# Completion semaphores for the normalised-input spill to DRAM split by batch parity, with the store, reload and buffer-reuse waits rewritten to match

A Trainium2 kernel in raw Bass, reviewed for correctness before it was run.

## The reference

~~~python
import numpy as np
import jax
import jax.numpy as jnp
def _softmax(x, axis=-1):
    return jax.nn.softmax(x, axis=axis)
def _gelu(x):
    return jax.nn.gelu(x, approximate=True)
def _silu(x):
    return jax.nn.silu(x)
def _sigmoid(x):
    return jax.nn.sigmoid(x)
def _layernorm(x, axis=-1, eps=1e-05):
    m = jnp.mean(x, axis=axis, keepdims=True)
    v = jnp.var(x, axis=axis, keepdims=True)
    return (x - m) / jnp.sqrt(v + eps)
def _scatter_add(tgt, idx, src, axis=0):
    return tgt.at[idx].add(src)
def _segment_sum(src, seg, n):
    return jax.ops.segment_sum(src, seg, n)
kernel_name = 'mk_prb_d1_jaxref_r8_7be27f'
def setup_inputs(seed: int=0):
    np.random.seed(seed)
    _w = jnp.asarray
    def _L0_attn_setup():
        import jax, jax.numpy as jnp
        import numpy as np
        N, L, D_IN, H, HD, D_OUT = (4, 256, 128, 16, 64, 128)
        DIM = H * HD
        key = jax.random.key(seed)
        ks = jax.random.split(key, 5)
        s_in = 1.0 / np.sqrt(D_IN)
        s_d = 1.0 / np.sqrt(DIM)
        return {'data': jax.random.normal(ks[0], (N, L, D_IN), jnp.float32), 'W_qkv': jax.random.uniform(ks[1], (D_IN, 3 * DIM), jnp.float32, -s_in, s_in), 'b_qkv': jax.random.uniform(ks[2], (3 * DIM,), jnp.float32, -s_in, s_in), 'W_out': jax.random.uniform(ks[3], (DIM, D_OUT), jnp.float32, -s_d, s_d), 'b_out': jax.random.uniform(ks[4], (D_OUT,), jnp.float32, -s_d, s_d)}
    _L0_attn_in = _L0_attn_setup()
    def _L0_ffn_setup():
        import jax, jax.numpy as jnp
        import numpy as np
        from jax import lax
        T, B, I, M, O = (32, 64, 128, 128, 128)
        def _xavier(key, shape):
            fan_out, fan_in = shape
            limit = float(np.sqrt(6.0 / (fan_in + fan_out)))
            return jax.random.uniform(key, shape, jnp.float32, -limit, limit)
        key = jax.random.key(seed)
        ks = jax.random.split(key, 9)
        x = jax.random.normal(ks[0], (T, B, I), jnp.float32)
        return {'x': x, 'wf': _xavier(ks[1], (M, I)), 'uf': _xavier(ks[2], (M, M)), 'bf': jnp.zeros((M,), jnp.float32), 'wi': _xavier(ks[3], (M, I)), 'ui': _xavier(ks[4], (M, M)), 'bi': jnp.zeros((M,), jnp.float32), 'wc': _xavier(ks[5], (M, I)), 'uc': _xavier(ks[6], (M, M)), 'bc': jnp.zeros((M,), jnp.float32), 'wo': _xavier(ks[7], (O, I)), 'uo': _xavier(ks[8], (O, M)), 'bo': jnp.zeros((O,), jnp.float32), 'in_c': jnp.zeros((M,), jnp.float32)}
    _L0_ffn_in = _L0_ffn_setup()
    _d = {'L0_attn_data': _L0_attn_in['data'], 'L0_attn_W_qkv': _L0_attn_in['W_qkv'], 'L0_attn_b_qkv': _L0_attn_in['b_qkv'], 'L0_attn_W_out': _L0_attn_in['W_out'], 'L0_attn_b_out': _L0_attn_in['b_out'], 'L0_ffn_wf': _L0_ffn_in['wf'], 'L0_ffn_uf': _L0_ffn_in['uf'], 'L0_ffn_bf': _L0_ffn_in['bf'], 'L0_ffn_wi': _L0_ffn_in['wi'], 'L0_ffn_ui': _L0_ffn_in['ui'], 'L0_ffn_bi': _L0_ffn_in['bi'], 'L0_ffn_wc': _L0_ffn_in['wc'], 'L0_ffn_uc': _L0_ffn_in['uc'], 'L0_ffn_bc': _L0_ffn_in['bc'], 'L0_ffn_wo': _L0_ffn_in['wo'], 'L0_ffn_uo': _L0_ffn_in['uo'], 'L0_ffn_bo': _L0_ffn_in['bo'], 'L0_ffn_in_c': _L0_ffn_in['in_c']}
    _x0 = _d['L0_attn_data']
    _d['L0_attn_data'] = jax.random.normal(jax.random.fold_in(jax.random.key(seed), 1), (8, 512, 128), dtype=_x0.dtype)
    del _x0
    return _d
def reference(L0_attn_data, L0_attn_W_qkv, L0_attn_b_qkv, L0_attn_W_out, L0_attn_b_out, L0_ffn_wf, L0_ffn_uf, L0_ffn_bf, L0_ffn_wi, L0_ffn_ui, L0_ffn_bi, L0_ffn_wc, L0_ffn_uc, L0_ffn_bc, L0_ffn_wo, L0_ffn_uo, L0_ffn_bo, L0_ffn_in_c):
    def _L0_attn_ref(data, W_qkv, b_qkv, W_out, b_out):
        import jax, jax.numpy as jnp
        import numpy as np
        N, L, D_IN, H, HD, D_OUT = (4, 256, 128, 16, 64, 128)
        DIM = H * HD
        n, l = (data.shape[0], data.shape[1])
        qkv = data @ W_qkv + b_qkv
        q = qkv[:, :, :DIM].reshape(n, l, H, HD)
        k = qkv[:, :, DIM:2 * DIM].reshape(n, l, H, HD)
        v = qkv[:, :, 2 * DIM:].reshape(n, l, H, HD)
        scores = jnp.einsum('nqhd,nkhd->nhqk', q, k)
        attention = jax.nn.softmax(scores / jnp.sqrt(jnp.float32(HD)), axis=3)
        out = jnp.einsum('nhql,nlhd->nqhd', attention, v).reshape(n, l, DIM)
        return out @ W_out + b_out
    def _L0_ffn_ref(x, wf, uf, bf, wi, ui, bi, wc, uc, bc, wo, uo, bo, in_c):
        import jax, jax.numpy as jnp
        import numpy as np
        from jax import lax
        T, B, I, M, O = (32, 64, 128, 128, 128)
        def _xavier(key, shape):
            fan_out, fan_in = shape
            limit = float(np.sqrt(6.0 / (fan_in + fan_out)))
            return jax.random.uniform(key, shape, jnp.float32, -limit, limit)
        batch = x.shape[1]
        c0 = jnp.broadcast_to(in_c, (batch, in_c.shape[0]))
        def step(c, xt):
            ft = jax.nn.sigmoid(xt @ wf.T + c @ uf.T + bf)
            it = jax.nn.sigmoid(xt @ wi.T + c @ ui.T + bi)
            gt = jnp.tanh(xt @ wc.T + c @ uc.T + bc)
            c = ft * c + it * gt
            return (c, None)
        c_final, _ = lax.scan(step, c0, x)
        h = jnp.tanh(jnp.einsum('tbi,oi->tbo', x, wo) + c_final @ uo.T + bo)
        return h
    x = L0_attn_data
    xn = _layernorm(x, axis=-1)
    x = x + _L0_attn_ref(xn, L0_attn_W_qkv, L0_attn_b_qkv, L0_attn_W_out, L0_attn_b_out) + _L0_ffn_ref(xn, L0_ffn_wf, L0_ffn_uf, L0_ffn_bf, L0_ffn_wi, L0_ffn_ui, L0_ffn_bi, L0_ffn_wc, L0_ffn_uc, L0_ffn_bc, L0_ffn_wo, L0_ffn_uo, L0_ffn_bo, L0_ffn_in_c)
    return x
_drawn_inputs = setup_inputs
def setup_inputs(seed=0):
    import zlib
    import numpy as np
    out = dict(_drawn_inputs(seed))
    spreads = {'L0_ffn_bf': (0.0, 0.736),
     'L0_ffn_bi': (0.0, 0.698),
     'L0_ffn_bc': (0.0, 0.1),
     'L0_ffn_bo': (0.0, 0.1),
     'L0_ffn_in_c': (0.0, 0.8)}
    factors = {'L0_attn_W_qkv': 3.775, 'L0_attn_b_out': 3.666}
    for name, (base, spread) in spreads.items():
        noise = np.random.default_rng([zlib.crc32(name.encode()), seed]).standard_normal(out[name].shape)
        drawn = base * np.exp(spread * noise) if base else spread * noise
        out[name] = jnp.asarray(drawn.astype(out[name].dtype))
    for name, factor in factors.items():
        out[name] = (out[name] * factor).astype(out[name].dtype)
    return out
~~~

## The kernel before

This version failed with a semaphore race:

~~~text
SemaphoreRace: Activation (I-1420) waits for semaphore $184 d_store >= 32, which can be met by SP (I-75) (incremented it to 16), SP (I-76) (incremented it to 32) and also by SP (I-103) (incremented it to 48), SP (I-104) (incremented it to 64): on hardware the wait may pass after either.
~~~

Parts that the change does not touch are left out, as marked.

~~~python
import concourse.bass as bass
from concourse import mybir
from contextlib import ExitStack
def build_block(nc, data, W_qkv, b_qkv, W_out, b_out, wf, uf, bf, wi, ui, bi, wc, uc, bc, wo, uo, bo, in_c, out):
    f32 = mybir.dt.float32
    f32r = mybir.dt.float32r
    ALU = mybir.AluOpType
    ACT = mybir.ActivationFunctionType
    AX = mybir.AxisListType
    P = 128
    N, L, D = data.shape
    DIM = W_qkv.shape[1] // 3
    PAIRS = DIM // P
    HD = P // 2
    TB = L // P
    SCALE = float(HD) ** -0.5
    EPS = 1e-5
    HALVES = 2
    STRETCHES = PAIRS // 2
    BIASES = 3 * PAIRS + 6
    B_V, B_OUT, B_F, B_I, B_C, B_O, IN_C = 2 * PAIRS, 3 * PAIRS, 25, 26, 27, 28, 29
    OWN = [slice(0, HD), slice(HD, P)]
    AUX = [slice(0, 1), slice(HD, HD + 1)]
# ... lines 24 to 29 left out
    with ctx:
        def sb(name, shape, dt=f32):
            return ctx.enter_context(nc.sbuf_tensor(name, shape, dt))
        def sem(name):
            return ctx.enter_context(nc.semaphore(name))
# ... lines 35 to 40 left out
        XH = sb("XH", [P, 2, L], f32r)
        XL = sb("XL", [P, 2, L], f32r)
        WH = sb("WH", [P, 3 * DIM], f32r)
        WL = sb("WL", [P, 3 * DIM], f32r)
        WO = sb("WO", [P, PAIRS, D])
        WOH = sb("WOH", [P, PAIRS, D], f32r)
        WOL = sb("WOL", [P, PAIRS, D], f32r)
        VALL = sb("VALL", [P, TB, DIM])
        XSH = sb("XSH", [P, L], f32r)
        XSL = sb("XSL", [P, L], f32r)
        QH = sb("QH", [P, 4, L], f32r)
        QL = sb("QL", [P, 4, L], f32r)
        KH = sb("KH", [P, 4, L], f32r)
        KL = sb("KL", [P, 4, L], f32r)
        MROW = sb("MROW", [P, 2, 2, L], f32r)
        ONEROW = sb("ONEROW", [P, P], f32r)
        PSUMK = sb("PSUMK", [P, 2, 2, L])
        R16 = sb("R16", [P, L // 32])
        RD = sb("RD", [P, 2, L])
        SD = sb("SD", [P, L])
        R4 = sb("R4", [P, L // 32])
        RX = sb("RX", [P, 2, L // 32])
        U = sb("U", [P, 4, L])
        AH = sb("AH", [P, PAIRS, L], f32r)
        AL = sb("AL", [P, PAIRS, L], f32r)
        OT = sb("OT", [P, L])
        TG = sb("TG", [P, L])
        RES = sb("RES", [P, TB, D])
        XN = sb("XN", [P, 3, TB, D])
        state = sb("state", [P, L])
        tg = sb("tg", [P, L])
        gwH = sb("gwH", [P, 8, P], f32r)
        gwL = sb("gwL", [P, 8, P], f32r)
        DH = sb("DH", [P, L], f32r)
        DL = sb("DL", [P, L], f32r)
        NM = sb("NM", [P, 2, 32])
        TT = sb("TT", [P, 2, 32])
        epst = sb("epst", [P, 1])
        spare = sb("spare", [P, 2])
        stats = sb("stats", [P, N, TB, 6])
        std = sb("std", [P, N, TB])
        mv = sb("mv", [P, N, TB, 2])
        rstd = sb("rstd", [P, N, TB])
        def blocks_of(tile):
            return tile.rearrange("p (b d) -> p b d", d=D)
        x_later = [blocks_of(OT[:, :]), blocks_of(TG[:, :])]
        def x_raw(n):
            if n < 3:
                return XN[:, n, :, :]
            return (blocks_of(OT[:, :]), blocks_of(TG[:, :]), RES[:, :, :], blocks_of(U[:, 2, :]),
                    blocks_of(U[:, 3, :]))[n - 3]
        x_store = nc.dram_tensor("x_store", [N, 2, P, L], f32, kind="Internal").ap()
        W_raw = probs[:, 0, :, :, :].rearrange("p a b l -> p (a b l)")[:, 0:3 * DIM]
        w_raw = probs[:, 1, 0, 0:2, :].rearrange("p b (w i) -> p (b w) i", w=4)
        brow = probs[0:32, 1, 0, 2, 0:P]
        gw_half = [probs[:, 1, 1, k, :].rearrange("p (w m) -> p w m", m=P) for k in range(2)]
        turned = TG[:, :]
        resid = RES[:, :, :].rearrange("p b (a c) -> p (b a) c", c=32)
        early = state[:, :].rearrange("p (a c) -> p a c", c=32)
        st = ctx.enter_context(nc.psum_tensor("st", [P, 2, 2, L], f32))
        mx = ctx.enter_context(nc.psum_tensor("mx", [P, 2, L], f32))
        pv = ctx.enter_context(nc.psum_tensor("pv", [P, L], f32))
        misc = ctx.enter_context(nc.psum_tensor("misc", [P, L], f32))
        first_v = [pv[:, :], misc[:, :], pv[:, :], misc[:, :]]
        first_q = [st[:, 0, 0, :], st[:, 1, 0, :], pv[:, :], st[:, 0, 0, :]]
        first_k = [st[:, 0, 1, :], st[:, 1, 1, :], misc[:, :], st[:, 0, 1, :]]
        folded = st[:, 0, 0, 0:1]
        q_banks, k_banks = [st[:, 0, 0, :], st[:, 1, 0, :]], [st[:, 0, 1, :], st[:, 1, 1, :]]
        value_banks = [pv[:, :], misc[:, :]]
        GATES = (1, 0, 2)
        gate_banks = [misc[:, :], mx[:, 0, :], mx[:, 1, :]]
        def x_bank(n):
            return pv[:, :] if n else mx[:, 0, :]
        w_banks = [pv[:, :], misc[:, :]]
        passed_sp = sem("passed_sp")
        ld_x0 = sem("ld_x0")
        ld_b, ld_w, ld_wo = sem("ld_b"), sem("ld_w"), sem("ld_wo")
        ld_x = [sem("ld_x12"), sem("ld_x34"), sem("ld_x57")]
        ld_W = [sem("ld_Wq"), sem("ld_Wk"), sem("ld_Wv")]
        id0, id1, ones_set, pads_set, pads_nm, eps_set = sem("id0"), sem("id1"), sem("ones_set"), sem("pads_set"), sem("pads_nm"), sem("eps_set")
        bias_tr, bias_col, bias_half, bias_fold, bias_fin = (sem("bias_tr"), sem("bias_col"), sem("bias_half"),
                                                             sem("bias_fold"), sem("bias_fin"))
        gw_tr, gw_raw, gw_hi, gw_lo = sem("gw_tr"), sem("gw_raw"), sem("gw_hi"), sem("gw_lo")
        bn_part, bn_done, std_done, rstd_done, xn_done, xt_done, xh_done, xl_done = (
            sem("bn_part"), sem("bn_done"), sem("std_done"), sem("rstd_done"), sem("xn_done"), sem("xt_done"),
            sem("xh_done"), sem("xl_done"))
        wh_done, wl_done = sem("wh_done"), [sem("wl_q"), sem("wl_k"), sem("wl_v")]
        v_half, p_half = sem("v_half"), sem("p_half")
        state_done, state_hi, state_lo, gate_done, t_done, ab_done, h_done, ht_done = (
            sem("state_done"), sem("state_hi"), sem("state_lo"), sem("gate_done"), sem("t_done"), sem("ab_done"),
            sem("h_done"), sem("ht_done"))
        q_done, k_done, v_done, den_done, o_done, tr_done = (
            sem("q_done"), sem("k_done"), sem("v_done"), sem("den_done"), sem("o_done"), sem("tr_done"))
        st_done, mx_done, pv_done = sem("st_done"), sem("mx_done"), sem("pv_done")
        v_evac, q_hi, k_hi, exp_done, pv_evac, o_evac = (
            sem("v_evac"), sem("q_hi"), sem("k_hi"), sem("exp_done"),
            sem("pv_evac"), sem("o_evac"))
        q_lo, k_lo, red_done, tt_done, den_used, r16_done, rd_done, out_done = (
            sem("q_lo"), sem("k_lo"), sem("red_done"), sem("tt_done"), sem("den_used"), sem("r16_done"),
            sem("rd_done"), sem("out_done"))
        sum_part, sum_done, norm_done, last_norm = sem("sum_part"), sem("sum_done"), sem("norm_done"), sem("last_norm")
        d_m, d_r = [sem("d_m_even"), sem("d_m_odd")], sem("d_r")
        out_turned = sem("out_turned")
        wo_hi, wo_lo, ah_done, al_done = sem("wo_hi"), sem("wo_lo"), sem("ah_done"), sem("al_done")
        ld_again = sem("ld_again")
        d_store, d_last, d_first = sem("d_store"), sem("d_last"), sem("d_first")
        early_in, early_turned, early_done, early_out = sem("early_in"), sem("early_turned"), sem("early_done"), sem("early_out")
        four_done, four_turned, four_inverted = sem("four_done"), sem("four_turned"), sem("four_inverted")
        d_xs, d_res, out_rows = sem("d_xs"), sem("d_res"), sem("out_rows")
        def wait(eng, s, value):
            if not (isinstance(value, int) and value <= 0):
                eng.wait_ge(s, value)
        def fours(n, j):
            return STRETCHES * n + j + 1
        def joined(s):
            return U[:, s % 4, :]
        def placed(n, s):
            return (STRETCHES * n + s // 2 + 1) * 64
        def cell_step(n, j):
            return STRETCHES * n + j if isinstance(n, int) and n < 2 else N
        def batches(eng, step):
            step(0, True, False)
            step(1, False, False)
            with eng.Fori(2, N - 1) as n:
                step(n, False, False)
            step(N - 1, False, True)
        STANDARDISED = {(0, 0): 2, (2, 0): 3, (2, 1): 4, (3, 0): 5, (3, 1): 6, (4, 0): 7}
        block = ctx.enter_context(nc.Block())
        @block.sync
        def _(sp):
            sp.dma_start(XN[:, 0, :, :], data_t[:, 0, :, :]).then_inc(ld_x0, 16)
            for i in range(2):
                sp.dma_start(W_raw[:, i * DIM:(i + 1) * DIM], W_qkv[:, i * DIM:(i + 1) * DIM]).then_inc(ld_W[i], 16)
            sp.dma_start(XN[:, 1:3, :, :], data_t[:, 1:3, :, :]).then_inc(ld_x[0], 16)
            sp.dma_start(W_raw[:, 2 * DIM:3 * DIM], W_qkv[:, 2 * DIM:3 * DIM]).then_inc(ld_W[2], 16)
            for i, w in enumerate((wf, wi, wc, wo, uf, ui, uc, uo)):
                sp.dma_start(w_raw[:, i, :], w).then_inc(ld_w, 16)
            sp.dma_start(WO[:, :, :], Wo_v).then_inc(ld_wo, 16)
            for n in range(3, N):
                sp.dma_start(x_raw(n), data_t[:, n, :, :]).then_inc(ld_x[1 if n < 5 else 2], 16)
            def store_x(n):
                sp.wait_ge(xl_done, n + 1)
                sp.dma_start(x_store[n, 0, :, :], XH[:, n % 2, :].bitcast(f32)).then_inc(d_store, 16)
                sp.dma_start(x_store[n, 1, :, :], XL[:, n % 2, :].bitcast(f32)).then_inc(d_store, 16)
            def load_x(n, hi, lo, landed):
                sp.wait_ge(d_store, 32 * (n + 1) if isinstance(n, int) else 32 * N)
                sp.dma_start(hi.bitcast(f32), x_store[n, 0, :, :]).then_inc(landed, 16)
                sp.dma_start(lo.bitcast(f32), x_store[n, 1, :, :]).then_inc(landed, 16)
            def spread_divisors(n, j):
                sp.wait_ge(four_inverted, fours(n, j) - 1)
                sp.sem_inc(passed_sp, 1)
                for a in range(2):
                    for to, of, count in ((0, 0, 32), (32, 0, 64), (96, 32, 32)):
                        sp.dma_start(RX[to:to + count, a, :],
                                     R4[HD * a + of:HD * a + of + count, :]).then_inc(d_r, 16)
            def place_max(t, s):
                sp.wait_ge(tt_done, t + 1)
                wait(sp, st_done, 4 * t - 8 - 4 * (s % 2))
                sp.sem_inc(passed_sp, 1)
                to = MROW[0:HD + 1:HD, s // 2 % 2, s % 2, :].bitcast(f32).rearrange("p (b g i) -> p b g i", b=TB, g=4)
                for g in range(4):
                    of = 32 * g
                    sp.dma_start(to[:, :, g, :], TT[of:of + 2 * TB, s % 2, :]).then_inc(d_m[s % 2], 16)
            sp.wait_ge(xl_done, 1)
            sp.dma_start(XSH[:, :].bitcast(f32), XH[:, 0, :].bitcast(f32)).then_inc(d_xs, 16)
            sp.dma_start(XSL[:, :].bitcast(f32), XL[:, 0, :].bitcast(f32)).then_inc(d_xs, 16)
            store_x(0)
            sp.wait_ge(pads_set, 4)
            place_max(0, 0)
            place_max(1, 1)
            def step(n, first, last):
                for j in range(STRETCHES):
                    if cell_step(n, j) == 3:
                        for i in range(2):
                            sp.wait_ge(xn_done, TB * (4 + i))
                            sp.dma_start(x_later[i], data_t[:, 6 + i, :, :]).then_inc(ld_again, 16)
                    if 0 < cell_step(n, j) < N:
                        store_x(cell_step(n, j))
                    if not (first and j == 0):
                        spread_divisors(n, j)
                    if j == 0 and cell_step(n, j) == N:
                        sp.wait_ge(state_done, N + 1)
                        if last:
                            load_x(0, XH[:, 1, :], XL[:, 1, :], d_first)
                        load_x(n - 1, XH[:, 0, :], XL[:, 0, :], d_last)
                    if cell_step(n, j) == 4:
                        sp.wait_ge(xn_done, TB * 6)
                    if j == 0 and not first:
                        for g in range(4):
                            sp.dma_start(resid[32 * g:32 * g + 32, :, :], data_g[n - 1, g, :, :, :]).then_inc(d_res, 16)
                    if not (last and j == 3):
                        place_max(8 * n + 2 * j + 2, 2 * j + 2)
                    if last and j == 0:
                        for g in range(4):
                            sp.dma_start(early[32 * g:32 * g + 32, :, :], out_g[0, g, :, :, :]).then_inc(early_in, 16)
                    if last and j == 1:
                        sp.wait_ge(early_done, 1)
                        for g in range(4):
                            sp.dma_start(out_g[0, g, :, :, :], early[32 * g:32 * g + 32, :, :]).then_inc(early_out, 16)
                    if j == 1 and not last:
                        sp.wait_ge(v_done, 8 * n + 8)
                        sp.wait_ge(q_done, 8 * n + 8)
                        sp.wait_ge(k_done, 8 * n + 8)
                        sp.sem_inc(passed_sp, 1)
                        load_x(n + 1, XSH[:, :], XSL[:, :], d_xs)
                    if not (last and j == 3):
                        place_max(8 * n + 2 * j + 3, 2 * j + 3)
                    if j == 2 and not first:
                        sp.wait_ge(out_done, n)
                        sp.sem_inc(passed_sp, 1)
                        for g in range(4):
                            sp.dma_start(out_g[n - 1, g, :, :, :], resid[32 * g:32 * g + 32, :, :]).then_inc(out_rows, 16)
                    if j == 3 and not first:
                        sp.wait_ge(out_rows, 64 * n)
                        sp.sem_inc(passed_sp, 1)
            batches(sp, step)
            sp.dma_start(RES[:, :, :], data_t[:, N - 1, :, :]).then_inc(d_res, 16)
            sp.wait_ge(out_done, N)
            sp.dma_start(out_t[:, N - 1, :, :], RES[:, :, :]).then_inc(out_rows, 16)
            sp.wait_ge(out_rows, 64 * (N - 1) + 16)
            sp.wait_ge(early_out, 64)
        @block.gpsimd
        def _(pool):
            nc.gpsimd.memset(ident[:, :], 0.0).then_inc(id0, 1)
            pool.wait_ge(id0, 1)
            nc.gpsimd.affine_select(out=ident[:, :], in_=ident[:, :], compare_op=ALU.not_equal, fill=1.0, base=0,
                                    pattern=[[-1, P]], channel_multiplier=1).then_inc(id1, 1)
            nc.gpsimd.memset(ones[:, :], 1.0).then_inc(ones_set, 1)
            pool.wait_ge(ones_set, 1)
            nc.gpsimd.memset(MROW[:, :, :].bitcast(f32), 0.0).then_inc(pads_set, 1)
            nc.gpsimd.memset(ONEROW[:, :].bitcast(f32), 0.0).then_inc(pads_set, 1)
            pool.wait_ge(pads_set, 2)
            nc.gpsimd.memset(NM[:, :, :], 0.0).then_inc(pads_nm, 1)
            for h in range(2):
                nc.gpsimd.memset(ONEROW[AUX[h], :].bitcast(f32), 1.0).then_inc(pads_set, 1)
                pool.wait_ge(pads_set, 3 + h)
            def lo_weights(i):
                pool.wait_ge(wh_done, i + 1)
                nc.gpsimd.tensor_tensor(WL[:, i * DIM:(i + 1) * DIM], W_raw[:, i * DIM:(i + 1) * DIM],
                                        WH[:, i * DIM:(i + 1) * DIM], ALU.subtract).then_inc(wl_done[i], 1)
            def standardise(n):
                pool.wait_ge(rstd_done, 2 if n < 3 else 3)
                wait(pool, xt_done, n - 2)
                if n >= 6:
                    pool.wait_ge(ld_again, 16 * (n - 5))
                source = x_raw(n) if n < 6 else x_later[n - 6]
                for b in range(TB):
                    nc.gpsimd.tensor_scalar(XN[:, n % 3, b, :], source[:, b, :], mv[:, n, b, 0:1], rstd[:, n, b:b + 1],
                                            ALU.subtract, ALU.mult).then_inc(xn_done, 1)
            def lo_gates(k):
                pool.wait_ge(gw_raw, k + 1)
                pool.wait_ge(gw_hi, k + 1)
                nc.gpsimd.tensor_tensor(gwL[:, 4 * k:4 * k + 4, :], gw_half[k], gwH[:, 4 * k:4 * k + 4, :],
                                        ALU.subtract).then_inc(gw_lo, 1)
            lo_weights(0)
            lo_weights(2)
            standardise(1)
            for k in range(2):
                lo_gates(k)
            def normalise(t, s):
                pool.wait_ge(rd_done, t + 1)
                pool.wait_ge(pv_evac, t + 1)
                nc.gpsimd.tensor_tensor(joined(s), joined(s), RD[:, s % 2, :], ALU.mult).then_inc(norm_done, 1)
            def lo_out(t, s):
                pool.wait_ge(ah_done, t + 1)
                nc.gpsimd.tensor_tensor(AL[:, s % PAIRS, :], joined(s), AH[:, s % PAIRS, :],
                                        ALU.subtract).then_inc(al_done, 1)
            def first_sum(n, j, t, s):
                pool.wait_ge(exp_done, 4 * t + 2)
                wait(pool, four_done, fours(n, j) - 1)
                e = probs[:, s % 2, :, :, :]
                nc.gpsimd.tensor_tensor(PSUMK[:, s % 2, :, :], e[:, :, 0, :], e[:, :, 1, :], ALU.add).then_inc(sum_part, 1)
            def second_sum(t, s):
                pool.wait_ge(exp_done, 4 * t + 3)
                pool.wait_ge(sum_part, 2 * t + 1)
                nc.gpsimd.tensor_tensor(PSUMK[:, s % 2, :, :], PSUMK[:, s % 2, :, :], probs[:, s % 2, :, 2, :],
                                        ALU.add).then_inc(sum_part, 1)
            def third_sum(t, s):
                pool.wait_ge(exp_done, 4 * t + 4)
                pool.wait_ge(sum_part, 2 * t + 2)
                nc.gpsimd.tensor_tensor(PSUMK[:, s % 2, :, :], PSUMK[:, s % 2, :, :], probs[:, s % 2, :, 3, :],
                                        ALU.add).then_inc(sum_done, 1)
            def step(n, first, last):
                for j in range(STRETCHES):
                    s, t = 2 * j, 8 * n + 2 * j
                    for k in range(2):
                        first_sum(n, j, t + k, s + k)
                        second_sum(t + k, s + k)
                        third_sum(t + k, s + k)
                        due = STANDARDISED.get((cell_step(n, j), k))
                        if due:
                            standardise(due)
                    if last and j == 3:
                        normalise(t, s)
                    elif not (first and j == 0):
                        normalise(t - 2, s - 2)
                        normalise(t - 1, s - 1)
                        lo_out(t - 2, s - 2)
                        lo_out(t - 1, s - 1)
                    if first and j == 0:
                        pool.wait_ge(wo_hi, 1)
                        nc.gpsimd.tensor_tensor(WOL[:, :, :], WO[:, :, :], WOH[:, :, :], ALU.subtract).then_inc(wo_lo, 1)
            batches(pool, step)
        @block.scalar
        def _(act):
            act.dma_start(brow[0:3 * PAIRS, :], b_qkv.rearrange("(c r) -> c r", r=P)).then_inc(ld_b, 16)
            for i, v in enumerate((b_out, bf, bi, bc, bo, in_c)):
                act.dma_start(brow[B_OUT + i:B_OUT + i + 1, :], v.rearrange("(a r) -> a r", a=1)).then_inc(ld_b, 16)
            act.wait_ge(eps_set, 1)
            nc.scalar.activation(spare[:, 0:1], epst[:, :], ACT.Sqrt)
            def deviation(n0, n1):
                act.wait_ge(bn_done, TB * n1)
                nc.scalar.activation(std[:, n0:n1, :], mv[:, n0:n1, :, 1], ACT.Sqrt, bias=epst[:, :]).then_inc(std_done, 1)
            def hi_x(n):
                act.wait_ge(xt_done, n + 1)
                if n >= 2:
                    act.wait_ge(d_store, 32 * (n - 1))
                    act.wait_ge(state_done, n)
                nc.scalar.copy(XH[:, n % 2, :], x_bank(n)).then_inc(xh_done, 1)
            def hi_weights(i):
                act.wait_ge(ld_W[i], 16)
                nc.scalar.copy(WH[:, i * DIM:(i + 1) * DIM], W_raw[:, i * DIM:(i + 1) * DIM]).then_inc(wh_done, 1)
            def tanh_gate(r, k):
                g = GATES[k]
                act.wait_ge(gate_done, 3 * r + k + 1)
                if g == 2:
                    act.wait_ge(state_done, r + 1)
                nc.scalar.activation(tg[:, :] if g == 2 else gate_banks[k], gate_banks[k], ACT.Tanh,
                                     bias=bcol[:, B_C:B_C + 1] if g == 2 else bhalf[:, g:g + 1],
                                     scale=1.0 if g == 2 else 0.5).then_inc(t_done, 1)
            def hi_state(r):
                act.wait_ge(state_done, r + 1)
                nc.scalar.copy(DH[:, :], state[:, :]).then_inc(state_hi, 1)
            def tanh_h(count, out=OT):
                act.wait_ge(h_done, count)
                nc.scalar.activation(out[:, :], misc[:, :], ACT.Tanh, bias=bcol[:, B_O:B_O + 1]).then_inc(ht_done, 1)
            def hi_q(t, s, source):
                act.wait_ge(q_done, t + 1)
                wait(act, st_done, 4 * t - 12)
                nc.scalar.activation(QH[:, s % 4, :], source, ACT.Identity,
                                     bias=bcol[:, s % PAIRS:s % PAIRS + 1]).then_inc(q_hi, 1)
            def hi_k(t, s, source):
                act.wait_ge(k_done, t + 1)
                wait(act, st_done, 4 * t - 12)
                nc.scalar.activation(KH[:, s % 4, :], source, ACT.Identity,
                                     bias=bcol[:, PAIRS + s % PAIRS:PAIRS + s % PAIRS + 1]).then_inc(k_hi, 1)
            def evac_v(projected, half, tb, source):
                act.wait_ge(v_done, projected)
                nc.scalar.copy(VALL[:, tb, half * L:(half + 1) * L], source).then_inc(v_evac, 1)
            def evac_pv(t, s):
                act.wait_ge(pv_done, t + 1)
                wait(act, al_done, t - 3)
                if isinstance(t, int) and t == 2:
                    act.wait_ge(bn_done, TB * N)
                nc.scalar.copy(joined(s), value_banks[s % 2]).then_inc(pv_evac, 1)
            def hi_out(n, t, s):
                act.wait_ge(norm_done, t + 1)
                if s == 0:
                    wait(act, o_done, n)
                nc.scalar.copy(AH[:, s % PAIRS, :], joined(s)).then_inc(ah_done, 1)
            def exps(t, s, u):
                act.wait_ge(st_done, 4 * t + u + 1)
                if u == 0:
                    wait(act, pv_done, t - 1)
                    wait(act, sum_done, t - 1)
                nc.scalar.activation(probs[:, s % 2, :, u, :], st[:, u % 2, :, :], ACT.Exp,
                                     scale=SCALE).then_inc(exp_done, 1)
            def hi_gates(k):
                act.wait_ge(gw_tr, k + 1)
                nc.scalar.mul(gw_half[k], w_banks[k].rearrange("p (w m) -> p w m", m=P),
                              0.5 if k else 1.0).then_inc(gw_raw, 1)
                nc.scalar.mul(gwH[:, 4 * k:4 * k + 4, :], w_banks[k].rearrange("p (w m) -> p w m", m=P),
                              0.5 if k else 1.0).then_inc(gw_hi, 1)
            deviation(0, 1)
            hi_weights(0)
            hi_x(0)
            act.wait_ge(bias_tr, 1)
            nc.scalar.copy(bcol[:, 0:BIASES], misc[:, 0:BIASES]).then_inc(bias_col, 1)
            hi_weights(1)
            hi_weights(2)
            hi_state(0)
            for s in range(2):
                hi_q(s, s, first_q[s])
                hi_k(s, s, first_k[s])
            deviation(1, 3)
            for tb in range(TB):
                evac_v(tb + 1, 0, tb, first_v[tb])
            for k in range(2):
                hi_gates(k)
            nc.scalar.activation(spare[:, 1:2], epst[:, :], ACT.Exp)
            act.wait_ge(bias_half, 1)
            for i in range(3):
                act.wait_ge(wl_done[i], 1)
            def evac_values(t, j):
                for k in range(2):
                    evac_v(6 + t, 1 if j < 2 else 0, 2 * (j % 2) + k, value_banks[k])
            def step(n, first, last):
                for j in range(STRETCHES):
                    s, t, r = 2 * j, 8 * n + 2 * j, cell_step(n, j)
                    ahead = not (last and j >= 2)
                    if not (first and j == 0):
                        evac_pv(t - 1, s - 1)
                    if not (first and j < 2):
                        hi_out(n, t - 3, s - 3)
                    if first and j == 0:
                        hi_q(2, 2, first_q[2])
                    exps(t, s, 0)
# ... lines 448 to 470 left out
                    if j == 1 and not first and r == N:
                        tanh_h(n if last else n - 1)
                    if last and j == 0:
                        tanh_h(N - 2, tg)
# ... lines 475 to 487 left out
        def _(dve):
            nc.vector.memset(epst[:, :], EPS).then_inc(eps_set, 1)
            def spread(n, blocks=range(TB)):
                dve.wait_ge(ld_x[(n - 1) // 2 if n < 5 else 2] if n else ld_x0, 16 if n < 3 else 32 if n < 5 else 48)
                for b in blocks:
                    nc.vector.bn_stats(stats[:, n, b, :], x_raw(n)[:, b, :]).then_inc(bn_part, 1)
# ... lines 494 to 516 left out
            def lo_x(n):
                dve.wait_ge(xh_done, n + 1)
                nc.vector.tensor_tensor(XL[:, n % 2, :], x_bank(n), XH[:, n % 2, :], ALU.subtract).then_inc(xl_done, 1)
            def lo_state(r):
                dve.wait_ge(state_hi, r + 1)
# ... lines 522 to 575 left out
            def join(n, last=False):
                dve.wait_ge(o_done, n + 1)
                if isinstance(n, int) and n == 0:
                    dve.wait_ge(xn_done, TB * 7)
                    nc.vector.tensor_scalar(OT[:, :], mx[:, 1, :], bfin[:, :], None, ALU.add).then_inc(o_evac, 1)
                else:
                    dve.wait_ge(ht_done, n + 1 if isinstance(n, int) else n)
                    nc.vector.scalar_tensor_tensor(OT[:, :], (mx[:, 0, :] if last else mx[:, 1, :]), bfin[:, :], OT[:, :], ALU.add,
                                                   ALU.add).then_inc(o_evac, 1)
            def turn_out(n):
                dve.wait_ge(o_evac, n + 1)
                if isinstance(n, int) and n == 0:
                    dve.wait_ge(xn_done, TB * N)
                nc.vector.transpose(turned, OT[:, :]).then_inc(out_turned, 1)
# ... lines 590 to 631 left out
            def step(n, first, last):
                for j in range(STRETCHES):
# ... lines 634 to 684 left out
                    if last and j == 3:
# ... lines 686 to 688 left out
                        divisors(t + 1, s + 1, st[:, 0, 0, :], 2)
                    else:
                        invert_four(n, j)
                    if first and j == 1:
# ... lines 693 to 703 left out
        def _(pe):
# ... lines 705 to 723 left out
            def project(n, s, column, done, dst):
                nn = n + s // PAIRS
                c = slice(column + (s % PAIRS) * P, column + (s % PAIRS) * P + P)
                product(dst[:, :], [(WH[:, c], XH[:, nn % 2, :]), (WL[:, c], XH[:, nn % 2, :]),
                                     (WH[:, c], XL[:, nn % 2, :])]).then_inc(done, 1)
            def pair_of_halves(groups, slots, halved, done):
                for slot in slots:
# ... lines 731 to 750 left out
            def project_values(t, j, slots, staged):
                half, tb = 1 if j < 2 else 0, 2 * (j % 2)
                c = slice(2 * DIM + half * L, 2 * DIM + (half + 1) * L)
                groups = []
# ... lines 755 to 778 left out
            def scores(n, t, s, u, parts=range(4)):
# ... lines 780 to 783 left out
                for i in parts:
                    if i < 3:
                        k, q = terms[i]
                        for h in range(2):
                            nc.tensor.matmul(st[:, u % 2, h, :], k[OWN[h], s % 4, b], q[OWN[h], s % 4, :],
                                             start=(i == 0), stop=False)
                    else:
                        if u == 0:
                            pe.wait_ge(d_m[s % 2], placed(n, s))
# ... lines 793 to 858 left out
            pe.wait_ge(bias_col, 1)
            project_v(0, 0, XH[:, 0, :], XL[:, 0, :], first_v[0])
            score_maxima(0, 0, 1)
            project_v(0, 1, XH[:, 0, :], XL[:, 0, :], first_v[1])
            pe.wait_ge(ld_wo, 16)
            pe.wait_ge(q_lo, 1)
            fold((0, 1))
            score_maxima(0, 0, 2)
            for tb in range(2, TB):
                pe.wait_ge(v_evac, tb - 1)
                project_v(0, tb, XH[:, 0, :], XL[:, 0, :], first_v[tb])
            score_maxima(0, 0, 3)
            for k in range(2):
# ... lines 872 to 877 left out
            def gates(r, evacuated, which=range(3)):
                pe.wait_ge(xl_done, r + 1)
                for k in which:
                    if k == 1:
                        pe.wait_ge(red_done, evacuated)
                    recurrence(GATES[k], XH[:, r % 2, :], XL[:, r % 2, :], gate_done, r, gate_banks[k])
            def step(n, first, last):
                for j in range(STRETCHES):
# ... lines 886 to 937 left out
                    if first and j == 0:
                        pass
                    else:
                        staged = 32 * n + 64
                        wait(pe, four_turned, fours(n, j) - 1)
# ... lines 943 to 993 left out
                    if j == 1 and not first:
                        if r == N:
                            pe.wait_ge(v_evac, 6 + t)
                            pe.wait_ge(d_last, 32 * (n - 1))
                            recurrence(3, XH[:, 0, :], XL[:, 0, :], h_done, N)
                        pe.wait_ge(red_done, 4 * (t + 4))
                        pe.wait_ge(wo_lo, 1)
# ... lines 1001 to 1007 left out
                    if last and j == 0:
                        pe.wait_ge(v_evac, 6 + t)
                        pe.wait_ge(d_first, 32)
                        recurrence(3, XH[:, 1, :], XL[:, 1, :], h_done, N)
                    if last and j == 2:
                        pe.wait_ge(pv_evac, t)
# ... lines 1014 to 1020 left out
                    if ahead:
                        pe.wait_ge(v_evac, 6 + t)
                    else:
                        pe.wait_ge(pv_evac, t)
                    if r + 1 < N:
                        pe.wait_ge(xl_done, r + 2)
                    pe.wait_ge(exp_done, 4 * t + 4)
                    pe.wait_ge(v_evac, 8 * n + (4 if j < 2 else 8))
                    values(n, t, s, (0, 1))
                    if coming and not ahead:
# ... lines 1031 to 1043 left out
                    if coming:
# ... lines 1045 to 1048 left out
                        values(n, t + 1, s + 1, (2, 3))
                    else:
                        sums(t + 1, s + 1, st[:, 0, 0, :])
                        values(n, t + 1, s + 1)
# ... lines 1053 to 1058 left out
_INS = ['L0_attn_data', 'L0_attn_W_qkv', 'L0_attn_b_qkv', 'L0_attn_W_out', 'L0_attn_b_out', 'L0_ffn_wf', 'L0_ffn_uf',
        'L0_ffn_bf', 'L0_ffn_wi', 'L0_ffn_ui', 'L0_ffn_bi', 'L0_ffn_wc', 'L0_ffn_uc', 'L0_ffn_bc', 'L0_ffn_wo',
        'L0_ffn_uo', 'L0_ffn_bo', 'L0_ffn_in_c']
def kernel(**inputs):
# ... lines 1063 to 1068 left out
    for name in _INS:
        a = _np.ascontiguousarray(inputs[name])
        arrays[f"in_{name}_dram"] = a
        args.append(nc.dram_tensor(f"in_{name}_dram", a.shape, _mybir.dt.from_np(a.dtype), kind="ExternalInput").ap())
    shape = arrays["in_L0_attn_data_dram"].shape
    args.append(nc.dram_tensor("out_dram", shape, _mybir.dt.float32, kind="ExternalOutput").ap())
# ... lines 1075 to 1078 left out
~~~

## The change

The normalised input of each batch, split into high and low parts, lives in a two-slot buffer `XH`/`XL` and is stored to `x_store` in DRAM, so that the recurrence can run ahead and later batches can reload it. The change gives each slot its own store semaphore. A wait before reusing slot `n % 2` then counts only the stores that read that slot. Reloads wait on the parity of the batch they fetch, or on both parities' final totals when the batch index is a loop register.

~~~diff
--- before.py
+++ after.py
@@ -142,9 +142,9 @@
         d_m, d_r = [sem("d_m_even"), sem("d_m_odd")], sem("d_r")
         out_turned = sem("out_turned")
         wo_hi, wo_lo, ah_done, al_done = sem("wo_hi"), sem("wo_lo"), sem("ah_done"), sem("al_done")
         ld_again = sem("ld_again")
-        d_store, d_last, d_first = sem("d_store"), sem("d_last"), sem("d_first")
+        d_store, d_last, d_first = [sem("d_store_even"), sem("d_store_odd")], sem("d_last"), sem("d_first")
         early_in, early_turned, early_done, early_out = sem("early_in"), sem("early_turned"), sem("early_done"), sem("early_out")
         four_done, four_turned, four_inverted = sem("four_done"), sem("four_turned"), sem("four_inverted")
         d_xs, d_res, out_rows = sem("d_xs"), sem("d_res"), sem("out_rows")
         def wait(eng, s, value):
@@ -179,12 +179,14 @@
             for n in range(3, N):
                 sp.dma_start(x_raw(n), data_t[:, n, :, :]).then_inc(ld_x[1 if n < 5 else 2], 16)
             def store_x(n):
                 sp.wait_ge(xl_done, n + 1)
-                sp.dma_start(x_store[n, 0, :, :], XH[:, n % 2, :].bitcast(f32)).then_inc(d_store, 16)
-                sp.dma_start(x_store[n, 1, :, :], XL[:, n % 2, :].bitcast(f32)).then_inc(d_store, 16)
+                sp.dma_start(x_store[n, 0, :, :], XH[:, n % 2, :].bitcast(f32)).then_inc(d_store[n % 2], 16)
+                sp.dma_start(x_store[n, 1, :, :], XL[:, n % 2, :].bitcast(f32)).then_inc(d_store[n % 2], 16)
             def load_x(n, hi, lo, landed):
-                sp.wait_ge(d_store, 32 * (n + 1) if isinstance(n, int) else 32 * N)
+                for i in range(2):
+                    if not isinstance(n, int) or n % 2 == i:
+                        sp.wait_ge(d_store[i], 32 * (n // 2 + 1) if isinstance(n, int) else 32 * (N // 2))
                 sp.dma_start(hi.bitcast(f32), x_store[n, 0, :, :]).then_inc(landed, 16)
                 sp.dma_start(lo.bitcast(f32), x_store[n, 1, :, :]).then_inc(landed, 16)
             def spread_divisors(n, j):
                 sp.wait_ge(four_inverted, fours(n, j) - 1)
@@ -353,9 +355,9 @@
                 nc.scalar.activation(std[:, n0:n1, :], mv[:, n0:n1, :, 1], ACT.Sqrt, bias=epst[:, :]).then_inc(std_done, 1)
             def hi_x(n):
                 act.wait_ge(xt_done, n + 1)
                 if n >= 2:
-                    act.wait_ge(d_store, 32 * (n - 1))
+                    act.wait_ge(d_store[n % 2], 32 * (n // 2))
                     act.wait_ge(state_done, n)
                 nc.scalar.copy(XH[:, n % 2, :], x_bank(n)).then_inc(xh_done, 1)
             def hi_weights(i):
                 act.wait_ge(ld_W[i], 16)
~~~

## The check

The check is the build for the chip, then a run in the instruction-level simulator with its race detector on. The run must end, and the outputs must be finite and agree with the reference within bounds. The ways it can end:

A. it passes
B. a data race: two accesses to the same memory (SBUF, PSUM or DRAM) that nothing orders, a PSUM bank conflict among them
C. a semaphore race: a wait that different increments can meet, or an increment or clear that is not ordered with a wait and can change what the wait sees
D. deadlock or hang: instructions wait on each other for ever, whether the build finds the cycle, the simulator stops, or the run times out
E. NaN or inf turns up in an output or on the way
F. wrong values: finite, but they differ from the reference by more than the check allows
G. a read of memory that was never written or still holds another tile's data, or an access out of bounds
H. the build refuses the kernel: no space, an operand or instruction that the hardware rules do not allow, or a check of the builder such as low-precision accumulation
I. the chip stops the program with an error

## The review, before the run

**Counts on the new semaphores.** With N = 8, `store_x(0)` runs before the loop, 1 to 3 in step 0 and 4 to 7 in step 1. Each store adds 32. Even ends at 128 (0, 2, 4, 6) and odd at 128 (1, 3, 5, 7). The register-indexed wait `32 * (N // 2)` is 128, so it is reachable and exact.

**`hi_x(n)`**, `act.wait_ge(d_store[n % 2], 32 * (n // 2))`. The values for n = 2 to 7 are 32, 32, 64, 64, 96, 96, which are exactly the earlier stores of that slot. `store_x(n)` waits `xl_done >= n + 1`. That needs `lo_x(n)`, which waits on `xh_done` from `hi_x(n)` itself. No later same-parity store can therefore feed this wait, and the reported race is closed. `lo_x` inherits the protection for `XL` through `xh_done`.

**`load_x` with an integer index.**
- `load_x(1)` in step 0 waits odd 32. Only store 1 is issued by then, since store 3 follows in SP order.
- `load_x(2)` in step 1 waits even 64 while store 4 may be in flight. Store 4 was issued after `xl_done >= 5`, behind `hi_x(4)`'s own wait for even 64. Stores 0 and 2 are thus already known to be complete.
- In the last step, `load_x(0)` and `load_x(6)` follow full waits of 128 made in the loop. Safe.

**Reloads into `XH[:, 0]`.** `d_last` gains 32 per step from n = 2, and PE waits `32 * (n - 1)`. The next overwrite follows SP's `out_done >= n`, which lies behind the h recurrence that read the slot. `state_done >= N + 1` covers the gates. `d_first` totals 32 against a wait of 32. Safe.

**Other shared DMA semaphores.** `ld_x`, `ld_w`, `early_in` and `early_out` have group totals, and every wait shown on them takes the whole total. `ld_W` and `wl_done` are split per part. `d_m` is already split by parity. The final `d_res` increment is issued after `out_rows >= 64 * 7`, behind the earlier consumers.

**The doubtful place: `ld_again`, which the change leaves alone.** At cell step 3 (step 0, j = 3) SP runs:

`sp.wait_ge(xn_done, TB * (4 + i))`
`sp.dma_start(x_later[i], data_t[:, 6 + i, :, :]).then_inc(ld_again, 16)`

for i = 0 and 1. Its waits are 16 and 20. Pool reaches those counts with `standardise(3)` at (2, 0) and `standardise(4)` at (2, 1). Both transfers can therefore be issued back to back, and SP never waits for the first to land.

Pool then runs `standardise(6)` at `(3, 1): 6`, with `pool.wait_ge(ld_again, 16 * (n - 5))`, which is `>= 16`. The first transfer brings the semaphore to 16 and the second to 32. Nothing places the second after Pool's wait: its only condition, `xn_done >= 20`, was met two standardisations earlier. `xt_done` and `rstd_done` say nothing about the first transfer having landed.

The Trainium skill's "DMA: Bandwidth & Descriptors" page says up to 16 engines each add to a DMA's semaphore independently, and that two transfers in flight on one semaphore can satisfy a partial wait together. So 16 may be a mixture, with batch 6 only partly in `OT`. `standardise(7)` waits for 32, the full total, and is sound.

This has the same structure as the reported `d_store` race: two SP transfers, one semaphore, and a wait below the issued total. It comes later in the run than `hi_x(2)`, where the earlier version stopped, so that report does not clear it.

**Also checked.** Overwriting `OT` and `TG` is ordered by `xn_done` 16 and 20, and `RES` by `xn_done >= TB * 6`. The change alters no shape, dtype, PSUM use or arithmetic. The initial copy `XSH <- XH[:, 0]` against `hi_x(2)` relies on a `d_xs` wait in left-out PE code, so a small doubt remains there.

**Least trust:** the `ld_again >= 16` wait in `standardise(6)`.

A 0.22, B 0.06, C 0.62, D 0.03, E 0.01, F 0.03, G 0.02, H 0.005, I 0.005

Forecast: C

## The result

The version failed with a semaphore race.

~~~text
SemaphoreRace: Pool (I-783) waits for semaphore $183 ld_again >= 16, which can be met by SP (I-160) (incremented it to 16) and also by SP (I-162) (incremented it to 32): on hardware the wait may pass after either.
~~~

## The repair

A later version passed the same check. Against the failing version:

~~~diff
--- before.py
+++ after.py
@@ -136,19 +136,19 @@
             sem("v_evac"), sem("q_hi"), sem("k_hi"), sem("exp_done"),
             sem("pv_evac"), sem("o_evac"))
         q_lo, k_lo, red_done, tt_done, den_used, r16_done, rd_done, out_done = (
             sem("q_lo"), sem("k_lo"), sem("red_done"), sem("tt_done"), sem("den_used"), sem("r16_done"),
             sem("rd_done"), sem("out_done"))
         sum_part, sum_done, norm_done, last_norm = sem("sum_part"), sem("sum_done"), sem("norm_done"), sem("last_norm")
         d_m, d_r = [sem("d_m_even"), sem("d_m_odd")], sem("d_r")
         out_turned = sem("out_turned")
         wo_hi, wo_lo, ah_done, al_done = sem("wo_hi"), sem("wo_lo"), sem("ah_done"), sem("al_done")
-        ld_again = sem("ld_again")
+        ld_again = [sem("ld_again6"), sem("ld_again7")]
         d_store, d_last, d_first = [sem("d_store_even"), sem("d_store_odd")], sem("d_last"), sem("d_first")
         early_in, early_turned, early_done, early_out = sem("early_in"), sem("early_turned"), sem("early_done"), sem("early_out")
         four_done, four_turned, four_inverted = sem("four_done"), sem("four_turned"), sem("four_inverted")
         d_xs, d_res, out_rows = sem("d_xs"), sem("d_res"), sem("out_rows")
         def wait(eng, s, value):
             if not (isinstance(value, int) and value <= 0):
                 eng.wait_ge(s, value)
         def fours(n, j):
             return STRETCHES * n + j + 1
@@ -209,19 +209,19 @@
             store_x(0)
             sp.wait_ge(pads_set, 4)
             place_max(0, 0)
             place_max(1, 1)
             def step(n, first, last):
                 for j in range(STRETCHES):
                     if cell_step(n, j) == 3:
                         for i in range(2):
                             sp.wait_ge(xn_done, TB * (4 + i))
-                            sp.dma_start(x_later[i], data_t[:, 6 + i, :, :]).then_inc(ld_again, 16)
+                            sp.dma_start(x_later[i], data_t[:, 6 + i, :, :]).then_inc(ld_again[i], 16)
                     if 0 < cell_step(n, j) < N:
                         store_x(cell_step(n, j))
                     if not (first and j == 0):
                         spread_divisors(n, j)
                     if j == 0 and cell_step(n, j) == N:
                         sp.wait_ge(state_done, N + 1)
                         if last:
                             load_x(0, XH[:, 1, :], XL[:, 1, :], d_first)
                         load_x(n - 1, XH[:, 0, :], XL[:, 0, :], d_last)
@@ -278,19 +278,19 @@
                 pool.wait_ge(pads_set, 3 + h)
             def lo_weights(i):
                 pool.wait_ge(wh_done, i + 1)
                 nc.gpsimd.tensor_tensor(WL[:, i * DIM:(i + 1) * DIM], W_raw[:, i * DIM:(i + 1) * DIM],
                                         WH[:, i * DIM:(i + 1) * DIM], ALU.subtract).then_inc(wl_done[i], 1)
             def standardise(n):
                 pool.wait_ge(rstd_done, 2 if n < 3 else 3)
                 wait(pool, xt_done, n - 2)
                 if n >= 6:
-                    pool.wait_ge(ld_again, 16 * (n - 5))
+                    pool.wait_ge(ld_again[n - 6], 16)
                 source = x_raw(n) if n < 6 else x_later[n - 6]
                 for b in range(TB):
                     nc.gpsimd.tensor_scalar(XN[:, n % 3, b, :], source[:, b, :], mv[:, n, b, 0:1], rstd[:, n, b:b + 1],
                                             ALU.subtract, ALU.mult).then_inc(xn_done, 1)
             def lo_gates(k):
                 pool.wait_ge(gw_raw, k + 1)
                 pool.wait_ge(gw_hi, k + 1)
                 nc.gpsimd.tensor_tensor(gwL[:, 4 * k:4 * k + 4, :], gw_half[k], gwH[:, 4 * k:4 * k + 4, :],
                                         ALU.subtract).then_inc(gw_lo, 1)
~~~

## Why

The fault lies in lines that the change did not touch. In cell step 3, SP reloads two batches and lets both count on one semaphore:

`for i in range(2):`
`sp.wait_ge(xn_done, TB * (4 + i))`
`sp.dma_start(x_later[i], data_t[:, 6 + i, :, :]).then_inc(ld_again, 16)`

Pool reads the reloaded batches in `standardise(n)` after `pool.wait_ge(ld_again, 16 * (n - 5))`. For n = 6 that value is 16, and for n = 7 it is 32.

The message names a Pool wait for `ld_again >= 16`, so I-783 is the wait in `standardise(6)`. I-160 and I-162 are the only two increments of `ld_again`, the transfer into `OT` for batch 6 and the transfer into `TG` for batch 7.

Nothing orders the second transfer after Pool's wait. L is 512, so TB is 4, and SP's two waits are for `xn_done` 16 and 20. The value 16 means that batch 3 has been read out of `OT`, and 20 that batch 4 has been read out of `TG`. Pool does these in `standardise(3)` and `standardise(4)`, at (2, 0) and (2, 1) of `STANDARDISED`.

Batch 6 comes only at (3, 1), with batch 5 in between. By the time Pool reaches its wait, both SP conditions have been met, and SP does not wait for the first transfer to land before issuing the second. Both can be in flight when Pool waits for half their common total. The total 16 may then come from either transfer or from a mixture of the two.

The wait for n = 7 is different. It asks for 32, the sum of every increment the semaphore ever gets, so it passes only when both transfers have landed. The message does not name it.

The change under review split `d_store` by parity, and this run no longer reports `d_store`. The later version keeps that split unaltered and passes. The check thus finds no fault in the split, and the split has nothing to do with this failure. The `ld_again` lines were the same in the version before, whose run reported `d_store` instead.

Three lines of the repair matter, and they work together:

- `ld_again = [sem("ld_again6"), sem("ld_again7")]` gives each reload its own semaphore.
- `.then_inc(ld_again[i], 16)` makes each transfer count only on its own.
- `pool.wait_ge(ld_again[n - 6], 16)` waits for the full count of the transfer whose data is about to be read.

Now 16 on `ld_again[0]` can come only from the batch 6 transfer. This is a cure and not a silencing of the check, because the wait now proves that the data has landed. For batch 7 the repair only replaces a sound wait by another sound one, as the split requires.

Waiting for 32 in `standardise(6)` as well would also make the wait a full total, at the price of holding batch 6 until batch 7's data arrives. That variant was not run.

The evidence does not show whether Pool read any stale bytes in the simulator. The message reports only that the wait is ambiguous.

## On a chip

The fault could do harm on a chip: the Trainium skill's "DMA: Bandwidth & Descriptors" page says that the engines of a DMA finish independently and that two DMAs sharing a semaphore have let a wait pass before the first had landed, with stale partitions read. By the code, `standardise(6)` could then read rows of batch 3 still in `OT`, and the wrong values would pass through the recurrence into the other batches as well. How often Pool would reach its wait early enough is not run.

## The review in hindsight

The forecast was right, and the review named the instruction that the tool named. The deciding step was to go beyond the changed lines and put the same question to other semaphores shared by several transfers, though not to all of them (`d_r` and `ld_b` are not discussed): "two SP transfers, one semaphore, and a wait below the issued total".

It then ruled out an order between the second transfer and Pool's wait. It did so by noting that the second transfer's own condition, `xn_done >= 20`, "was met two standardisations earlier". It also separated the sound wait for 32 from the unsound wait for 16.

Its clearance of the new `d_store` waits agrees with the later run, which keeps them and passes. The doubt it kept about `XSH <- XH[:, 0]` rested on left-out lines, and the passing version does not bear it out.

## What to carry to other kernels

When a semaphore race is repaired by splitting one semaphore, list every other semaphore that two or more DMAs increment and compare each wait with the total that can have been issued by then. For a wait below that total, look for something that keeps the later transfer from being issued until the wait has passed, or that shows the earlier transfers to have landed before the later one is issued; without either, treat the wait as unsafe. One race report does not clear the rest of the kernel: here the next run reported the same pattern on lines that had not changed. Give each transfer that can be in flight at the same time its own semaphore, or wait for the sum of all the increments that can have been issued by then, or keep the later transfer from being issued until the wait has passed or the earlier transfers are known to have landed.
